# A change to a kernel

A Trainium2 kernel in raw Bass. Each change is traced through the code before it is run; then its result is given, and at the end why.

## The inputs

From the reference program:

~~~python
kernel_name = 'mk_macaron_d1_jaxref_r8_08ded8'
~~~

The reference program's inputs, by name, type and shape:

~~~text
L0_attn_x: float32 [8, 512, 256]
L0_attn_w_q: float32 [256, 2048]
L0_attn_w_kv: float32 [256, 1024]
L0_attn_w_dense: float32 [2048, 256]
L0_ffn_sim_matrix: float32 [256, 16]
L0_ffn_gates: float32 [16]
L0_ffn_q_proj: float32 [16, 256, 128]
L0_ffn_k_proj: float32 [16, 256, 128]
L0_ffn_v_proj: float32 [16, 256, 128]
L0_ffn_o_proj: float32 [16, 128, 256]
~~~

## The kernel

This version passes the check below. Parts that the changes do not touch are left out, as marked.

~~~python
import math
from contextlib import ExitStack
import concourse.bass as bass
from concourse import mybir
ALU = mybir.AluOpType
ACT = mybir.ActivationFunctionType
AX = mybir.AxisListType
F32 = mybir.dt.float32
F32R = mybir.dt.float32r
BF16 = mybir.dt.bfloat16
F16 = mybir.dt.float16
P = 128
B, SEQ, C = 8, 512, 256
CK = C // P
QT = SEQ // P
TILES = B * QT
E, H = 16, 128
HEADS, GROUPS, D = 16, 4, 128
# ... lines 19 to 21 left out
SCALE = float(H) ** -0.5
MASKED = -1e30
BIGGEST = 3e38
QKV = 3 * H
OG = E // 2
WIDE = QKV + 2 * E
# ... lines 28 to 35 left out
def reach(eng, sem, value):
    if not isinstance(value, int) or value > 0:
        eng.wait_ge(sem, value)
def settle(eng):
    eng.nop(nofuse=True)
# ... lines 41 to 46 left out
HL = 2
K_COLS = GROUPS * D
Q_COLS = 1024
EARLY = 8
LATE = 4
class AttentionWeights:
    def __init__(self, nc, ctx, w_q, w_kv, w_dense):
# ... lines 54 to 61 left out
        self.loaded = [ctx.enter_context(nc.semaphore(f"aw_loaded{i}")) for i in range(EARLY)]
        self.hi = ctx.enter_context(nc.semaphore("aw_hi"))
        self.lo = ctx.enter_context(nc.semaphore("aw_lo"))
# ... lines 65 to 79 left out
    def parts(self, n, dst=None, stage=None):
        _, name, k, col, width = self.pieces[n]
        dst = self.early[name] if dst is None else dst
        if n < EARLY:
            stage = self.small[:, n] if n < LATE else self.big[:, n - LATE]
        else:
            stage = stage[:, (n - EARLY) % (LATE - 1)]
        return stage[:, 0:width], dst[:, 0, k, col:col + width], dst[:, 1, k, col:col + width]
    def wait_loaded(self, eng, n):
        eng.wait_ge(self.loaded[n % EARLY], 16 * (n // EARLY + 1))
# ... lines 90 to 93 left out
    def split_lo(self, dve, n, dst=None, stage=None):
        raw, hi, lo = self.parts(n, dst, stage)
        dve.wait_ge(self.hi, n + 1)
        dve.tensor_tensor(lo, raw, as_f32(hi), ALU.subtract).then_inc(self.lo, 1)
class Constants:
    def __init__(self, nc, ctx, m):
        def sb(n, shape):
            return ctx.enter_context(nc.sbuf_tensor(n, shape, F32))
        def sem(n):
            return ctx.enter_context(nc.semaphore(n))
        self.m = m
        self.sim = sb("sim", [P, CK, E])
        self.sq = sb("sim_sq", [P, CK, E])
        self.norm = sb("sim_norm", [P, E])
        self.rnorm = sb("sim_rnorm", [P, E])
        self.simn = sb("sim_unit", [P, CK, E])
        self.gate = sb("gate_rows", [P, E])
        self.loaded, self.filled, self.squared = sem("const_loaded"), sem("const_filled"), sem("sim_squared")
        self.summed, self.copied, self.clamped = sem("sim_summed"), sem("sim_copied"), sem("sim_clamped")
        self.powered, self.unit = sem("sim_powered"), sem("sim_unit_ready")
        self.hi, self.lo = sem("sim_hi_ready"), sem("sim_lo_ready")
        self.gexp, self.gsum = sem("gate_exp_ready"), sem("gate_sum_ready")
    def load(self, sp, sim_matrix, gates):
        sp.dma_start(self.sim[:], sim_matrix.rearrange("(k p) e -> p k e", p=P)).then_inc(self.loaded, 16)
        sp.dma_start(self.gate[:], gates.partition_broadcast(P)).then_inc(self.loaded, 16)
    def fill(self, pool, ones):
        m, filled = self.m, self.filled
# ... lines 121 to 137 stand in the diff
        pool.wait_ge(self.clamped, 1)
        pool.tensor_tensor(self.rnorm[:], self.norm[:], self.m.power[:, 0:E], ALU.pow).then_inc(self.powered, 1)
    def sums(self, pe, sums, ones):
        pe.wait_ge(self.filled, 1)
        pe.wait_ge(self.squared, 1)
        for k in range(CK):
            last = pe.matmul(sums, ones, self.sq[:, k], start=(k == 0), stop=(k == CK - 1))
        last.then_inc(self.summed, 1)
    def squares(self, dve):
        dve.wait_ge(self.loaded, 32)
        dve.tensor_tensor(self.sq[:], self.sim[:], self.sim[:], ALU.mult).then_inc(self.squared, 1)
    def sigmoids(self, dve):
        dve.wait_ge(self.gexp, 1)
        dve.tensor_scalar(self.gate[:], self.gate[:], 1.0, None, ALU.add).then_inc(self.gsum, 1)
# ... lines 152 to 156 left out
    def units(self, dve):
        dve.wait_ge(self.powered, 1)
        for k in range(CK):
            last = dve.tensor_tensor(self.simn[:, k], self.sim[:, k], self.rnorm[:], ALU.mult)
        last.then_inc(self.unit, 1)
    def split_lo(self, dve):
        dve.wait_ge(self.unit, 1)
        dve.wait_ge(self.hi, CK)
        for k in range(CK):
            last = dve.tensor_tensor(self.m.simw[:, k, E:2 * E], self.simn[:, k], as_f32(self.m.simw[:, k, 0:E]),
                                     ALU.subtract)
        last.then_inc(self.lo, 1)
    def gate_exps(self, act):
        act.wait_ge(self.loaded, 32)
        act.activation(self.gate[:], self.gate[:], ACT.Exp, scale=-1.0).then_inc(self.gexp, 1)
    def split_hi(self, act):
        act.wait_ge(self.unit, 1)
        for k in range(CK):
            act.activation(self.m.simw[:, k, 0:E], self.simn[:, k], ACT.Copy).then_inc(self.hi, 1)
def ffn_slots(eng, slot):
    for T in range(TILES + 2):
# ... lines 178 to 188 left out
def ffn(nc, m, name, aw, sim_matrix, gates, q_proj, k_proj, v_proj, o_proj, x_in, out):
    with ExitStack() as ctx:
        def sb(n, shape, dt=F32):
            return ctx.enter_context(nc.sbuf_tensor(f"{name}_{n}", shape, dt))
        def ps(n):
            return ctx.enter_context(nc.psum_tensor(f"{name}_{n}", [P, 512], F32))
        def sem(n):
            return ctx.enter_context(nc.semaphore(f"{name}_{n}"))
        def mix_half(e, half):
            if e == 0 and half == 0:
                return wm[:, 0:CK * WIDE].rearrange("p (k n) -> p k n", k=CK)[:, :, 0:QKV]
            at = CK * WIDE + (2 * e + half - 1) * CK * QKV
# ... lines 201 to 203 left out
        at = nc.sbuf_base
        wm = sb("mix_weights", [P, CK * WIDE + (2 * E - 1) * CK * QKV], F32R)
        wo = sb("out_weights", [P, OG, 2, 2 * C], F32R)
        stage_mix = nc.alloc_sbuf_tensor_at(f"{name}_mix_stage", [P, STAGE_MIX, CK * QKV], F32,
                                            offset=nc.sbuf_base - 4 * OG * 2 * 2 * C)
        stage_out = sb("out_stage", [P, STAGE_OUT, 2 * C])
# ... lines 210 to 212 left out
        rstd = sb("ln_rstd", [P, 2])
        y = sb("y", [P, 2, C])
        y_sq = sb("y_squares", [P, C])
# ... lines 216 to 218 left out
        yT = sb("yT", [P, 2, 2, C], F32R)
# ... lines 220 to 237 left out
        g_rsum = sb("gate_rsum", [P, 1])
        w = sb("w", [P, QT, E])
        w_out = sb("w_out", [P, 2, E])
        acc = sb("mix_sums", [P, 2, 2, QKV])
        qkv = sb("qkv", [P, QKV])
# ... lines 243 to 249 stand in the diff
        p_rsum = sb("prob_rsum", [P, 1])
        pT = sb("probT", [P, QT, 2, P], F32R)
        av_half = sb("av_half", [P, P])
        av = sb("av", [P, P])
        avT = sb("avT", [P, 2, 2, P], F32R)
        odd = sb("out_odd", [P, 2, C])
# ... lines 256 to 258 left out
        sc = ps("scores")
        pt = ps("probs_av")
        const = Constants(nc, ctx, m) if aw else None
        if aw:
            aw.place(nc, at, stage_out)
        if const:
            x_first, x_rest = [sem(f"x_first{i}") for i in range(3)], sem("x_rest")
        mix_loaded, out_loaded = m.mix_loaded, m.out_loaded
        w_hi, w_lo, w_lo_pool = m.w_hi, m.w_lo, m.w_lo_pool
        nth = 0 if const else 1
        stats_done, mv_done, var_done, rstd_done = sem("stats"), sem("mv"), sem("var_eps"), sem("rstd")
        y_done, ss_done, ss_min_done, rn_done = sem("y"), sem("y_ss"), sem("y_ss_min"), sem("y_rn")
        yT_tr, yT_hi, yT_lo = sem("yT_tr"), sem("yT_hi"), sem("yT_lo")
        sim_in, head_ready, dot_read, logit_done, top_done = sem("sim_in"), sem("head_rdy"), sem("dot_read"), sem("logit"), sem("top")
        pool_gate, key_top_done, g_exp_done = sem("pool_gate"), sem("key_top"), sem("g_exp")
        kept_done, rsum_done, w_done, w_out_done = sem("kept"), sem("g_rsum"), sem("w"), sem("w_out")
# ... lines 275 to 281 stand in the diff
        x_merged = sem("x_merged")
        if out is not None:
            stored = sem("stored")
        block = ctx.enter_context(nc.Block())
        def staged(eng, n):
# ... lines 287 to 300 left out
        def last_tile_past(eng, size):
            eng.wait_ge(mix_ready, (E - 1) * (TILES - 1) + -(-size // (8 * CK * QKV)) - 1)
        def early_split_hi(act, n):
            last_tile_past(act, aw.end[aw.pieces[n][1]] - at)
            aw.split_hi(act, n)
        def weight_halves(n):
            if n < E:
                return (stage_mix[:, n % STAGE_MIX, :].rearrange("p (k n) -> p k n", k=CK), mix_half(n, 0),
# ... lines 309 to 318 left out
        def _(sp):
            def load_x(sp, sem, t0, t1):
                sp.dma_start(m.x[:, t0:t1, :], x_rows[:, t0:t1, :]).then_inc(sem, 16)
# ... lines 322 to 358 left out
            if aw:
                for n in range(EARLY):
# ... lines 361 to 365 left out
                    src, _, _, _, width = aw.pieces[n]
                    raw = aw.parts(n)[0]
                    sp.dma_start(raw, src).then_inc(aw.loaded[n % EARLY], 16)
            if out is not None:
# ... lines 370 to 374 left out
                sp.wait_ge(stored, 16 * B)
        @block.tensor
        def _(pe):
# ... lines 378 to 392 left out
            def transpose_y(T, t):
# ... lines 394 to 397 left out
                for k in range(CK):
                    last = pe.transpose(tr[:, k * P:(k + 1) * P], y[:, t % 2, k * P:(k + 1) * P], m.ident[:])
                last.then_inc(yT_tr, 1)
            def mix_first(T, t):
# ... lines 402 to 406 left out
                reach(pe, mix_done, E * (T - 1) + 1)
                n = 0
                for k in range(CK):
                    for h, wh in ((0, 0), (0, 1), (1, 0)):
                        moving = mix_half(0, 1)[:, k] if wh else gate_columns(slice(0, WIDE))[:, k]
                        width = QKV if wh else WIDE
                        last = pe.matmul(head[:, 0:width], yT[:, t % 2, h, k * P:(k + 1) * P], moving,
                                         start=(n == 0), stop=(n == 3 * CK - 1))
                        n += 1
                last.then_inc(head_ready, 1)
            def mix(T, t, e):
# ... lines 418 to 420 left out
                bank = ring[mix_bank(T, e)]
                n = 0
                for k in range(CK):
                    for h, wh in ((0, 0), (1, 0), (0, 1)):
                        last = pe.matmul(bank[:, 0:QKV], yT[:, t % 2, h, k * P:(k + 1) * P], mix_half(e, wh)[:, k],
                                         start=(n == 0), stop=(n == 3 * CK - 1))
                        n += 1
                last.then_inc(mix_ready, 1)
            def transpose_qk(T, t):
                pe.wait_ge(merged, 2 * T + 1)
                pe.wait_ge(yT_lo, (T + 3) if inside(T + 2, 0) else TILES)
                for i in range(2):
                    last = pe.transpose(tr[:, i * P:(i + 1) * P], qkv[:, i * H:(i + 1) * H], m.ident[:])
                last.then_inc(qk_tr, 1)
            def scores(T, t):
                n = (t + 1) * P
                pe.wait_ge(qk_hi, T + 1)
# ... lines 438 to 445 stand in the diff
                for j in range(t + 1):
                    last = pe.transpose(pt[:, j * P:(j + 1) * P], prob[:, j * P:(j + 1) * P], m.ident[:])
                last.then_inc(pt_tr, 1)
            def attend(T, t):
                pe.wait_ge(pt_hi, T + 1)
                pe.wait_ge(pt_lo, T + 1)
                pe.wait_ge(v_lo, T + 1)
                for j in range(t + 1):
                    for half in range(2):
                        last = pe.matmul(pt[:, 0:2 * P], v[:, j, half], pT[:, j].rearrange("p h q -> p (h q)"),
                                         start=(j == 0 and half == 0), stop=(j == t and half == 1))
                last.then_inc(av_ready, 1)
            def project(T, t, g, bank):
# ... lines 459 to 463 left out
                for i, (h, wh) in enumerate(((0, 0), (1, 0), (0, 1))):
                    last = pe.matmul(bank[:], avT[:, t % 2, h], wo[:, g, wh], start=(i == 0), stop=(i == 2))
                last.then_inc(out_ready, 1)
            def slot(T, t):
                for e in range(E):
# ... lines 469 to 478 left out
                    if e == 6 and inside(T, 1):
                        scores(T - 1, (t + 3) % QT)
                    if e == 9 and inside(T, 1):
                        transpose_probs(T - 1, (t + 3) % QT)
                    if e == 12 and inside(T, 1):
# ... lines 484 to 490 stand in the diff
        @block.vector
        def _(dve):
            def ln_stats(T, t):
                if const and isinstance(T, int) and T < QT:
                    dve.wait_ge(x_first[min(T, 2)], 16)
                elif const:
                    dve.wait_ge(x_rest, 16 * (B - 1))
                dve.bn_stats(stats[:, t % 2], tile_of(m.x, T)).then_inc(stats_done, 1)
            def ln_aggregate(T, t):
                dve.wait_ge(stats_done, T + 1)
                reach(dve, var_done, T - 1)
                settle(dve)
                dve.bn_aggr(mv[:, t % 2], stats[:, t % 2]).then_inc(mv_done, 1)
            def ln_apply(T, t):
                dve.wait_ge(rstd_done, T + 1)
                reach(dve, yT_tr, T - 1)
                reach(dve, ss_done, T - 1)
                dve.tensor_scalar(y[:, t % 2], tile_of(m.x, T), mv[:, t % 2, 0:1], rstd[:, t % 2:t % 2 + 1],
                                  ALU.subtract, ALU.mult).then_inc(y_done, 1)
            def split_y(T, t):
                dve.wait_ge(yT_hi, T + 1)
                dve.tensor_tensor(yT[:, t % 2, 1], tr[:, 0:C], as_f32(yT[:, t % 2, 0]), ALU.subtract).then_inc(yT_lo, 1)
            def gate_dot(T, t):
# ... lines 514 to 516 left out
                dve.tensor_tensor(dot[:], head[:, QKV:QKV + E], dot[:], ALU.add).then_inc(dot_read, 1)
            def gate_logit(T, t):
                dve.wait_ge(dot_read, T + 1)
                dve.wait_ge(rn_done, T + 1)
                reach(dve, pool_gate, 9 * T)
                dve.scalar_tensor_tensor(logit[:], dot[:], y_rn[:, t % 2:t % 2 + 1], m.sig[:],
                                         ALU.mult, ALU.subtract).then_inc(logit_done, 1)
            def gate_top(T, t):
                dve.wait_ge(logit_done, 3 * T + 2)
                settle(dve)
# ... lines 527 to 531 left out
            def gate_kept(T, t):
                dve.wait_ge(pool_gate, 9 * T + 9)
                dve.wait_ge(g_exp_done, T + 1)
                dve.tensor_tensor(g_kept[:], g_exp[:], chosen[:], ALU.mult).then_inc(kept_done, 1)
            def gate_sum(T, t):
                dve.wait_ge(kept_done, T + 1)
                dve.tensor_reduce(g_sum[:], g_kept[:], AX.X, ALU.add).then_inc(logit_done, 1)
# ... lines 539 to 541 left out
            def gate_weights(T, t):
                dve.wait_ge(rsum_done, T + 1)
                dve.tensor_scalar(w[:, t], g_kept[:], g_rsum[:, 0:1], None, ALU.mult).then_inc(w_done, 1)
            def sum_mix(T, t, e):
                into = acc[:, t % 2, e % 2]
                bank = ring[mix_bank(T, e)] if e else head
                if e == 0:
                    dve.wait_ge(w_done, T + 1)
                if e < 2:
                    reach(dve, merged, 2 * T - 2)
# ... lines 552 to 557 left out
                if e < 2:
                    dve.tensor_scalar(into, bank[:, 0:QKV], w[:, t, e:e + 1], None, ALU.mult).then_inc(mix_done, 1)
                else:
                    dve.scalar_tensor_tensor(into, bank[:, 0:QKV], w[:, t, e:e + 1], into,
                                             ALU.mult, ALU.add).then_inc(mix_done, 1)
            def sum_output(T, t, g, bank):
# ... lines 564 to 571 left out
                dve.scalar_tensor_tensor(x, bank[:, 0:C], wt[:, 2 * g:2 * g + 1], x, ALU.mult, ALU.add)
                if g == 0:
                    dve.tensor_scalar(odd[:, t % 2], bank[:, C:2 * C], wt[:, 1:2], None, ALU.mult).then_inc(out_done, 1)
                else:
                    dve.scalar_tensor_tensor(odd[:, t % 2], bank[:, C:2 * C], wt[:, 2 * g + 1:2 * g + 2], odd[:, t % 2],
                                             ALU.mult, ALU.add).then_inc(out_done, 1)
            def split_qk(T, t):
                dve.wait_ge(qk_hi, T + 1)
# ... lines 580 to 589 stand in the diff
                dve.tensor_tensor(pT[:, 0:t + 1, 1], pt[:, 0:n].rearrange("p (j q) -> p j q", q=P),
                                  as_f32(pT[:, 0:t + 1, 0]), ALU.subtract).then_inc(pt_lo, 1)
            def prob_rsum(T, t):
                dve.wait_ge(exp_done, T + 1)
                dve.reciprocal(p_rsum[:], p_sum[:]).then_inc(p_rsum_done, 1)
            def output_weights(T, t):
                dve.wait_ge(p_rsum_done, T + 1)
                dve.tensor_scalar(w_out[:, t % 2], w[:, t], p_rsum[:, 0:1], 0.5, ALU.mult, ALU.mult).then_inc(w_out_done, 1)
            def sum_av(T, t):
                dve.wait_ge(av_ready, T + 1)
                dve.tensor_copy(av_half[:], pt[:, P:2 * P]).then_inc(av_half_done, 1)
                reach(dve, av_lo, T)
                dve.wait_ge(av_half_done, T + 1)
                dve.tensor_tensor(av[:], pt[:, 0:P], av_half[:], ALU.add).then_inc(av_done, 1)
            def split_weights(n):
                if n in ON_POOL:
                    return
                raw, hi, lo = weight_halves(n)
                hi_done(dve, n)
                dve.tensor_tensor(lo, raw, as_f32(hi), ALU.subtract).then_inc(w_lo, 1)
# ... lines 610 to 668 left out
            if const:
                const.units(dve)
            split_y(0, 0)
            if const:
                const.split_lo(dve)
# ... lines 674 to 689 left out
        def _(act):
            def y_squares(T, t):
                act.wait_ge(y_done, T + 1)
                reach(act, ss_min_done, T - 1)
                reach(act, ss_done, T)
                act.activation(y_sq[:], y[:, t % 2], ACT.Square, accum_out=y_ss[:, t % 2:t % 2 + 1]).then_inc(ss_done, 1)
            def split_y(T, t):
                act.wait_ge(yT_tr, T + 1)
                act.activation(yT[:, t % 2, 0], tr[:, 0:C], ACT.Copy).then_inc(yT_hi, 1)
            def split_qk(T, t):
                act.wait_ge(qk_tr, T + 1)
                act.activation(qT[:, 0], tr[:, 0:P], ACT.Copy)
                act.activation(kT[:, t, 0], tr[:, P:2 * P], ACT.Copy).then_inc(qk_hi, 1)
            def gate_exp(T, t):
                act.wait_ge(pool_gate, 9 * T + 3)
                reach(act, kept_done, T)
# ... lines 706 to 715 stand in the diff
                act.wait_ge(pt_tr, T + 1)
                act.activation(pT[:, 0:t + 1, 0], pt[:, 0:n].rearrange("p (j q) -> p j q", q=P), ACT.Copy).then_inc(pt_hi, 1)
            def split_weights(n):
                raw, hi, lo = weight_halves(n)
                staged(act, n)
# ... lines 721 to 724 left out
            def slot(T, t):
                for e in range(E):
# ... lines 727 to 740 left out
                    if aw and T == TILES - 1 and e >= E - LATE:
                        early_split_hi(act, e - (E - LATE))
                    if aw and T == TILES and e < EARLY - LATE:
                        early_split_hi(act, LATE + e)
            if const:
                const.gate_exps(act)
            y_squares(0, 0)
            split_y(0, 0)
            if const:
                const.split_hi(act)
                act.wait_ge(const.lo, 1)
            act.activation(gate_columns(slice(QKV, WIDE)), as_f32(m.simw[:]), ACT.Copy).then_inc(sim_in, 1)
# ... lines 753 to 759 left out
        def _(pool):
            def ln_rstd(T, t):
                pool.wait_ge(mv_done, T + 1)
                reach(pool, rstd_done, T)
                settle(pool)
                pool.tensor_scalar(var_eps[:], mv[:, t % 2, 1:2], LN_EPS, None, ALU.add).then_inc(var_done, 1)
                pool.wait_ge(var_done, T + 1)
                reach(pool, y_done, T - 1)
                pool.tensor_tensor(rstd[:, t % 2:t % 2 + 1], var_eps[:], m.power[:, 0:1], ALU.pow).then_inc(rstd_done, 1)
# ... lines 769 to 776 left out
            def gate_choice(T, t):
# ... lines 778 to 783 left out
                pool.tensor_scalar(neg_max[:], top[:, 0:1], 0.0, -1.0, ALU.max, ALU.mult).then_inc(pool_gate, 1)
                pool.tensor_scalar(gated[:], logit[:], 0.0, None, ALU.max).then_inc(pool_gate, 1)
                pool.tensor_scalar(at_second[:], logit[:], top[:, 1:2], None, ALU.is_ge)
                pool.tensor_scalar(at_first[:], logit[:], top[:, 0:1], None, ALU.is_ge).then_inc(pool_gate, 1)
                pool.wait_ge(pool_gate, n + 4)
                pool.tensor_tensor(at_rank[:], at_second[:], m.rank[:], ALU.mult).then_inc(pool_gate, 1)
                pool.wait_ge(pool_gate, n + 5)
                pool.tensor_tensor(key[:], at_rank[:], at_first[:], ALU.add).then_inc(pool_gate, 1)
                pool.tensor_scalar(active[:], logit[:], 0.0, None, ALU.is_gt).then_inc(pool_gate, 1)
            def gate_chosen(T, t):
# ... lines 794 to 797 left out
                pool.tensor_scalar(fallback[:], key[:], key_top[:, 1:2], idle[:, 0:1], ALU.is_ge, ALU.mult).then_inc(pool_gate, 1)
                pool.wait_ge(pool_gate, n + 8)
                pool.tensor_tensor(chosen[:], fallback[:], active[:], ALU.add).then_inc(pool_gate, 1)
            def merge_qkv(T, t):
# ... lines 802 to 804 left out
                pool.tensor_tensor(qkv[:, 0:2 * H], a[:, 0, 0:2 * H], a[:, 1, 0:2 * H], ALU.add).then_inc(merged, 1)
                reach(pool, v_lo, T)
                pool.tensor_tensor(qkv[:, 2 * H:], a[:, 0, 2 * H:], a[:, 1, 2 * H:], ALU.add).then_inc(merged, 1)
# ... lines 808 to 819 left out
            def merge_x(T, t):
                pool.wait_ge(out_done, OG * T + OG)
                x = tile_of(m.x, T)
                pool.tensor_tensor(x, x, odd[:, t % 2], ALU.add).then_inc(x_merged, 1)
            def split_weights(n):
                raw, hi, lo = weight_halves(n)
                hi_done(pool, n)
                pool.tensor_tensor(lo, raw, as_f32(hi), ALU.subtract).then_inc(w_lo_pool, 1)
            def slot(T, t):
# ... lines 829 to 835 left out
                if inside(T, -2):
                    ln_rstd(T + 2, nn)
# ... lines 838 to 851 left out
            if const:
                const.fill(pool, odd[:, 0, 0:P])
            ln_rstd(0, 0)
            if const:
                const.inverse_norm(pool)
            y_rnorm(0, 0)
            ln_rstd(1, 1)
# ... lines 859 to 862 left out
PT_STEP = 3 * P
PT_COLS = 13 * P
LAST_LAG = 3
PROB_SCALE = 2.0 ** 15
PROB_AT = (0, P, 3 * P, 6 * P)
# ... lines 868 to 882 stand in the diff
    n = [i for i, (uh, up, _) in enumerate(USES) if (uh, up) == (h, place)][0]
    return len(PROLOGUE) + ITEM_USES * b + n
def use_of(b, what):
    if what in NEXT_ITEM:
        return len(PROLOGUE) + ITEM_USES * (b - 1) + [w for _, _, w in USES].index(what) if not (
            isinstance(b, int) and b == 0) else PROLOGUE.index(what)
    return len(PROLOGUE) + ITEM_USES * b + [w for _, _, w in USES].index(what)
def attention_slots(slot):
    def run(eng):
        for b in range(B):
            for h in range(HEADS):
                slot(b, h)
        for h in range(LAST_LAG):
            slot(B, h)
# ... lines 897 to 899 left out
def unit(b, h, lag):
    item, head = (b, h - lag) if h >= lag else (b - 1, h - lag + HEADS)
    number = item * HEADS + head
    if isinstance(b, int) and not 0 <= number < B * HEADS:
        return None
    return item, head, number
def attention(nc, m, aw):
    with ExitStack() as ctx:
        def sb(n, shape, dt=F32):
            return ctx.enter_context(nc.sbuf_tensor(f"attn_{n}", shape, dt))
        def ps(n):
            return ctx.enter_context(nc.psum_tensor(f"attn_{n}", [P, 512], F32))
        def sem(n):
            return ctx.enter_context(nc.semaphore(f"attn_{n}"))
        kT = nc.alloc_sbuf_tensor_at("attn_kT", [P, GROUPS, HL, SEQ], F32R, offset=nc.sbuf_base)
        sb("early_space", [P, aw.words()])
        wk, wv, wq = aw.early["wk"], aw.early["wv"], aw.early["wq"]
        wd = sb("wd", [P, HL, 1, HEADS * C], F32R)
# ... lines 918 to 920 left out
        rstd = sb("ln_rstd", [P, QT])
        z = sb("z", [P, QT, C])
        zT = sb("zT", [P, HL, CK, SEQ], F32R)
        v = sb("v", [P, QT, HL, K_COLS], F32R)
        qT = sb("qT", [P, 2, HL, SEQ], F32R)
# ... lines 926 to 932 stand in the diff
        turned = sb("turned", [P, 2, HL * PROB_COLS], F16)
        stage = nc.alloc_sbuf_tensor_at("attn_dense_stage", [P, LATE - 1, Q_COLS], F32, offset=nc.sbuf_base)
        pT = sb("probsT", [P, HL, PT_COLS], F32R)
        cT = sb("ctxT", [P, 2, HL, SEQ], F32R)
        pj = [ps(f"projections{i}") for i in range(2)]
        sc = [ps(f"scores{i}") for i in range(QT - 1)]
# ... lines 939 to 945 stand in the diff
        t_landed, t_cast = [sem(f"turned{i}") for i in range(QT // 2)], sem("probsT")
        c_ready, c_hi, c_lo = sem("c_ready"), sem("c_hi"), sem("c_lo")
        d_ready, x_added = sem("d_ready"), sem("x_added")
        block = ctx.enter_context(nc.Block())
# ... lines 950 to 958 stand in the diff
                return bank[:], kT[:, what[1], 0], kT[:, what[1], 1]
            pair, j = what[1:]
            at = slice(pair * 2 * D, (pair + 1) * 2 * D)
            return bank[:, 0:2 * D], v[:, j, 0, at], v[:, j, 1, at]
        def prob_halves(i):
            at = HL * PROB_AT[i]
            return prob[:, at:at + HL * (i + 1) * P]
        def prob_half(half, i):
            return prob_halves(i).rearrange("p (j h k) -> p j h k", h=HL, k=P)[:, :, half]
        def landed(n, i):
            at = HL * PROB_AT[i]
            return turned[:, n % 2, at:at + HL * (i + 1) * P]
        def pair_of(i):
            return i // 2
        def pair_columns(buffer, pair):
            at, to = HL * PROB_AT[2 * pair], HL * (PROB_AT[2 * pair + 1] + (2 * pair + 2) * P)
            return buffer[:, at:to]
# ... lines 976 to 978 left out
        def scores_bank(i):
            return sc[turn_of(i) % (QT - 1)]
        def done_of(n, i):
            return QT * n + turn_of(i) + 1
        def has_projection(b, h, what):
            return not (isinstance(b, int) and (b == B or (b == B - 1 and h >= 14 and what in NEXT_ITEM)))
        @block.sync
        def _(sp):
            for n in range(EARLY, EARLY + LATE):
                if n == EARLY + LATE - 1:
                    sp.wait_ge(aw.lo, EARLY + 1)
                sp.dma_start(aw.parts(n, wd, stage)[0].rearrange("p (h c) -> p h c", c=C),
                             aw.pieces[n][0]).then_inc(aw.loaded[n % EARLY], 16)
            for n in range(B * HEADS):
                for pair in (1, 0):
                    sp.wait_ge(p_lo, done_of(n, 2 * pair))
                    reach(sp, t_cast, done_of(n - 2, 2 * pair))
                    sp.dma_start_transpose(pair_columns(turned[:, n % 2], pair).rearrange("p (j q) -> p j q", q=P),
                                           pair_columns(prob, pair)).then_inc(t_landed[pair], 16)
        @block.tensor
        def _(pe):
            def product(out_ap, stationary, moving, first, last):
                for n, (a, c) in enumerate(((0, 0), (1, 0), (0, 1))):
                    mm = pe.matmul(out_ap, stationary(a), moving(c), start=first and n == 0, stop=last and n == 2,
                                   skip_group_check=True)
                return mm
            def project(b, n, what):
# ... lines 1006 to 1017 stand in the diff
                else:
                    pair, j = what[1:]
                    for k in range(CK):
                        mm = product(bank[:, 0:2 * D], lambda a: zT[:, a, k, j * P:(j + 1) * P],
                                     lambda c: wv[:, c, k, pair * 2 * D:(pair + 1) * 2 * D], k == 0, k == CK - 1)
                mm.then_inc(pj_ready, 1)
            def scores(u, i):
                b, h, n = u
                if i == QT - 1:
                    pe.wait_ge(pj_lo, use_of(b, ("q", h)) + 1)
                    pe.wait_ge(pj_lo, use_of(b, ("k", h // PER)) + 1)
                reach(pe, s_max, done_of(n, QT - 1) if i == 0 else done_of(n - 1, 0 if i == QT - 1 else i))
                width = max(i + 1, 2) * P
                product(scores_bank(i)[:, 0:width], lambda a: qT[:, h % 2, a, i * P:(i + 1) * P],
                        lambda c: kT[:, h // PER, c, 0:width], True, True).then_inc(s_ready, 1)
            def attend(u):
                b, h, n = u
                pe.wait_ge(t_cast, QT * n + QT)
                if h == 0:
                    pe.wait_ge(pj_lo, use_of(b, ("v", 0, QT - 1)) + 1)
                if h == HEADS // 2:
                    pe.wait_ge(pj_lo, use_of(b, ("v", 1, QT - 1)) + 1)
                if n == 0:
                    pe.wait_ge(zeroed, HL)
                reach(pe, c_lo, n)
                g = h // PER
                for j in range(QT):
                    q0 = min(j, 2)
                    at = j * PT_STEP + q0 * P
                    mm = product(cx[:, q0 * P:SEQ], lambda a: v[:, j, a, g * D:(g + 1) * D],
                                 lambda c: pT[:, c, at:at + SEQ - q0 * P], j == 0, j == QT - 1)
                mm.then_inc(c_ready, 1)
            def dense(u, half):
# ... lines 1051 to 1053 left out
                if n == 0:
                    pe.wait_ge(aw.lo, EARLY + LATE)
                if h == 0:
                    reach(pe, x_added, 2 * b - 1 + half)
                for t in (2 * half, 2 * half + 1):
                    mm = product(dn[half][:, (t % 2) * C:(t % 2 + 1) * C], lambda a: cT[:, h % 2, a, t * P:(t + 1) * P],
                                 lambda c: wd[:, c, 0, h * C:(h + 1) * C], h == 0 and t % 2 == 0, h == HEADS - 1)
                if h == HEADS - 1:
                    mm.then_inc(d_ready, 1)
            def slot(b, h):
                now, last = unit(b, h, 0), unit(b, h, LAST_LAG)
                def place(p):
                    what = projections(h).get(p)
                    if what and has_projection(b, h, what):
                        project(b + 1 if h >= 14 and what in NEXT_ITEM else b, use_index(b, h, p), what)
                if last:
                    attend(last)
# ... lines 1071 to 1073 left out
                place("B")
# ... lines 1075 to 1077 left out
                place("C")
                if last:
                    dense(last, 0)
                place("D")
                if last:
                    dense(last, 1)
                place("E")
                place("F")
            for n, what in enumerate(PROLOGUE):
# ... lines 1087 to 1089 left out
        def _(dve):
            def layer_norm(b, t):
                T = b * QT + t
                dve.bn_stats(stats[:, t], tile_of(m.x, T)).then_inc(stats_done, 1)
                dve.wait_ge(stats_done, T + 1)
                reach(dve, var_done, T - QT + 1)
                settle(dve)
                dve.bn_aggr(mv[:, t], stats[:, t]).then_inc(mv_done, 1)
            def layer_norm_apply(b, t):
# ... lines 1099 to 1105 stand in the diff
                raw, hi, lo = use_halves(n, what)
                dve.wait_ge(pj_hi, n + 1)
                if what[0] == "q":
                    dve.scalar_tensor_tensor(lo, raw, SCALE, as_f32(hi), ALU.mult, ALU.subtract).then_inc(pj_lo, 1)
                else:
                    dve.tensor_tensor(lo, raw, as_f32(hi), ALU.subtract).then_inc(pj_lo, 1)
# ... lines 1112 to 1123 stand in the diff
                _, h, n = u
                dve.wait_ge(e_done, done_of(n, i))
                half = slice(i, i + 2)
                dve.reciprocal(p_rsum[:, h % 2, half], p_sum[:, h % 2, half]).then_inc(r_done, 1)
                dve.wait_ge(r_done, 4 * n + 3 - i)
                dve.tensor_scalar(p_factor[:, h % 2, half], p_rsum[:, h % 2, half], PROB_SCALE, None,
                                  ALU.mult).then_inc(r_done, 1)
            def split_probs(u, i):
                _, h, n = u
                dve.wait_ge(p_hi, done_of(n, i))
                at, width = PROB_AT[i], (i + 1) * P
                dve.scalar_tensor_tensor(prob_half(1, i), expo[:, at:at + width].rearrange("p (j k) -> p j k", k=P),
                                         p_factor[:, h % 2, i:i + 1], prob_half(0, i),
                                         ALU.mult, ALU.subtract).then_inc(p_lo, 1)
            def split_context(u):
                _, h, n = u
                dve.wait_ge(c_hi, n + 1)
                dve.scalar_tensor_tensor(cT[:, h % 2, 1], cx[:], 1.0 / PROB_SCALE, as_f32(cT[:, h % 2, 0]),
                                         ALU.mult, ALU.subtract).then_inc(c_lo, 1)
            def add_to_x(b):
                for half in range(2):
# ... lines 1145 to 1147 left out
                    dve.tensor_tensor(x, x, dn[half][:], ALU.add).then_inc(x_added, 1)
            def slot(b, h):
                now, prev, last = unit(b, h, 0), unit(b, h, 1), unit(b, h, LAST_LAG)
# ... lines 1151 to 1191 left out
        def _(act):
            def split(n, what):
                raw, hi, _ = use_halves(n, what)
                act.wait_ge(pj_ready, n + 1)
                act.activation(hi, raw, ACT.Copy, scale=SCALE if what[0] == "q" else 1.0).then_inc(pj_hi, 1)
            def exponential(u, i):
                _, h, n = u
                act.wait_ge(s_max, done_of(n, i))
                at, width = PROB_AT[i], (i + 1) * P
                act.activation(expo[:, at:at + width], expo[:, at:at + width], ACT.Exp, bias=s_bias[:, h % 2, i:i + 1],
                               scale=-1.0, accum_out=p_sum[:, h % 2, i:i + 1]).then_inc(e_done, 1)
            def split_probs(u, i):
# ... lines 1204 to 1206 left out
                at, width = PROB_AT[i], (i + 1) * P
                act.activation(prob_half(0, i), expo[:, at:at + width].rearrange("p (j k) -> p j k", k=P), ACT.Copy,
                               scale=p_factor[:, h % 2, i:i + 1]).then_inc(p_hi, 1)
            def split_context(u):
                _, h, n = u
                act.wait_ge(c_ready, n + 1)
                act.activation(cT[:, h % 2, 0], cx[:], ACT.Copy, scale=1.0 / PROB_SCALE).then_inc(c_hi, 1)
            def slot(b, h):
                now, prev, last = unit(b, h, 0), unit(b, h, 1), unit(b, h, LAST_LAG)
# ... lines 1216 to 1230 left out
                place("C")
                if now:
                    exponential(now, 0)
                place("D")
                place("E")
                place("F")
                if b == 0 and h < 2:
                    for n in (EARLY + 2 * h, EARLY + 2 * h + 1):
                        aw.split_hi(act, n, wd, stage)
            for n, what in enumerate(PROLOGUE):
# ... lines 1241 to 1243 left out
        def _(pool):
            def ln_rstd(b, t):
                T = b * QT + t
                pool.wait_ge(mv_done, T + 1)
                reach(pool, rstd_done, T - QT + 1)
                settle(pool)
                pool.tensor_scalar(var_eps[:, t:t + 1], mv[:, t, 1:2], LN_EPS, None, ALU.add).then_inc(var_done, 1)
                pool.wait_ge(var_done, T + 1)
                reach(pool, z_done, T - QT + 1)
                pool.tensor_tensor(rstd[:, t:t + 1], var_eps[:, t:t + 1], m.power[:, 0:1], ALU.pow).then_inc(rstd_done, 1)
            def cast_turned(u, i):
                b, h, n = u
                pool.wait_ge(t_landed[pair_of(i)], 16 * (n + 1))
                reach(pool, c_ready, n)
                pool.tensor_copy(cast(i), landed(n, i).rearrange("p (j h q) -> p j h q", h=HL, q=P)).then_inc(t_cast, 1)
            def slot(b, h):
                u = unit(b, h, 2)
                if u:
                    if u[2] + 1 < B * HEADS:
                        pool.wait_ge(p_lo, done_of(u[2] + 1, 0))
                    for i in reversed(range(QT)):
# ... lines 1265 to 1277 stand in the diff
            attention_slots(slot)(pool)
def program(nc, inputs, out):
    x_in, w_q, w_kv, w_dense, sim_matrix, gates, q_proj, k_proj, v_proj, o_proj = inputs
    with ExitStack() as ctx:
        def sb(n, shape, dt=F32):
            return ctx.enter_context(nc.sbuf_tensor(n, shape, dt))
# ... lines 1284 to 1291 stand in the diff
        m.sig = sb("sigmoid_gates", [P, E])
        m.simw = sb("sim_weights", [P, CK, 2 * E], F32R)
        m.mix_loaded = [ctx.enter_context(nc.semaphore(f"mix_loaded{i}")) for i in range(MIX_IN_FLIGHT)]
        m.out_loaded = [ctx.enter_context(nc.semaphore(f"out_loaded{i}")) for i in range(OUT_IN_FLIGHT)]
        m.w_hi, m.w_lo, m.w_lo_pool = [ctx.enter_context(nc.semaphore(n)) for n in ("w_hi", "w_lo", "w_lo_pool")]
        m.aw = AttentionWeights(nc, ctx, w_q, w_kv, w_dense)
        ffn(nc, m, "ffn1", m.aw, sim_matrix, gates, q_proj, k_proj, v_proj, o_proj, x_in, None)
        attention(nc, m, m.aw)
# ... lines 1300 to 1302 left out
def kernel(**inputs):
# ... lines 1304 to 1313 left out
    out = nc.dram_tensor("out_0_dram", (B, SEQ, C), F32, kind="ExternalOutput").ap()
# ... lines 1315 to 1317 left out
~~~

## The check

Each version is built for the chip and then run in the instruction-level simulator with its race detector on. The run must end, and the outputs must be finite and agree with the reference within bounds. A version can fail by a data race, a semaphore race, a deadlock, NaN or inf, wrong values, a read of memory that it has not written, or a refusal by the build. The simulator fills memory that was never written with NaN and refuses most reads of bytes that still belong to an earlier tile.

## Change 1, to the kernel above

~~~diff
--- before.py
+++ after.py
@@ -121,17 +121,15 @@
         pool.memset(ones, 1.0).then_inc(filled, 1)
         pool.memset(m.power[:], -0.5).then_inc(filled, 1)
         pool.memset(m.ident[:], 0.0).then_inc(filled, 1)
-        pool.memset(m.ident_bf[:], 0.0).then_inc(filled, 1)
-        pool.memset(m.mask[:], 0.0).then_inc(filled, 1)
+        pool.memset(m.causal[:], 0.0).then_inc(filled, 1)
         pool.iota(m.rank_i[:], pattern=[[-1, E]], base=E, channel_multiplier=0).then_inc(filled, 1)
-        pool.wait_ge(filled, 6)
-        for ident in (m.ident, m.ident_bf):
-            pool.affine_select(out=ident[:], in_=ident[:], compare_op=ALU.not_equal, fill=1.0, base=0,
-                               pattern=[[-1, P]], channel_multiplier=1).then_inc(filled, 1)
-        pool.affine_select(out=m.mask[:], in_=m.mask[:], compare_op=ALU.is_ge, fill=MASKED, base=0,
+        pool.wait_ge(filled, 5)
+        pool.affine_select(out=m.ident[:], in_=m.ident[:], compare_op=ALU.not_equal, fill=1.0, base=0,
+                           pattern=[[-1, P]], channel_multiplier=1).then_inc(filled, 1)
+        pool.affine_select(out=m.causal[:, SEQ - P:], in_=m.causal[:, SEQ - P:], compare_op=ALU.is_ge, fill=MASKED, base=0,
                            pattern=[[-1, P]], channel_multiplier=1).then_inc(filled, 1)
         pool.tensor_scalar(m.rank[:], m.rank_i[:], 1.0 / 64, None, ALU.mult).then_inc(filled, 1)
-        pool.wait_ge(filled, 10)
+        pool.wait_ge(filled, 8)
     def inverse_norm(self, pool):
         pool.wait_ge(self.copied, 1)
         pool.tensor_scalar(self.norm[:], self.norm[:], NORM_MIN ** 2, None, ALU.max).then_inc(self.clamped, 1)
@@ -243,7 +241,6 @@
         qT = sb("qT", [P, 2, P], F32R)
         kT = sb("kT", [P, QT, 2, P], F32R)
         v = sb("v", [P, QT, 2, H], F32R)
-        s_max = sb("score_neg_max", [P, 1])
         s_bias = sb("score_bias", [P, 1])
         prob = sb("prob", [P, SEQ])
         p_sum = sb("prob_sum", [P, 1])
@@ -275,7 +272,7 @@
         mix_ready, mix_done, out_ready, out_done = sem("mix_rdy"), sem("mix_done"), sem("out_rdy"), sem("out_done")
         merged, v_hi, v_lo = sem("merged"), sem("v_hi"), sem("v_lo")
         qk_tr, qk_hi, qk_lo = sem("qk_tr"), sem("qk_hi"), sem("qk_lo")
-        scores_ready, smax_done, sbias_done, exp_done = sem("scores_rdy"), sem("smax"), sem("sbias"), sem("exp")
+        scores_ready, sbias_done, exp_done = sem("scores_rdy"), sem("sbias"), sem("exp")
         p_rsum_done = sem("p_rsum")
         pt_tr, pt_hi, pt_lo, av_ready = sem("pt_tr"), sem("pt_hi"), sem("pt_lo"), sem("av_rdy")
         av_half_done, av_done, av_hi, av_lo = sem("av_half"), sem("av"), sem("av_hi"), sem("av_lo")
@@ -438,8 +435,8 @@
                 pe.wait_ge(qk_lo, T + 1)
                 out_ap = sc[:, 0:n].rearrange("p (j k) -> p j k", k=P)
                 for i, (h, kh) in enumerate(((0, 0), (1, 0), (0, 1))):
-                    pe.matmul(out_ap, qT[:, h], kT[:, 0:t + 1, kh], start=(i == 0), stop=False)
-                pe.matmul(sc[:, t * P:n], m.ident_bf[:], m.mask[:], start=False, stop=True).then_inc(scores_ready, 1)
+                    last = pe.matmul(out_ap, qT[:, h], kT[:, 0:t + 1, kh], start=(i == 0), stop=(i == 2))
+                last.then_inc(scores_ready, 1)
             def transpose_probs(T, t):
                 pe.wait_ge(exp_done, T + 1)
                 reach(pe, av_done, T)
@@ -484,7 +481,7 @@
                         attend(T - 1, (t + 3) % QT)
             if const:
                 const.sums(pe, sc[:, 0:E], odd[:, 0, 0:P])
-                pe.wait_ge(const.filled, 10)
+                pe.wait_ge(const.filled, 8)
             transpose_y(0, 0)
             mix_first(0, 0)
             ffn_slots(pe, slot)
@@ -580,10 +577,12 @@
                 dve.tensor_tensor(qT[:, 1], tr[:, 0:P], as_f32(qT[:, 0]), ALU.subtract)
                 dve.tensor_tensor(kT[:, t, 1], tr[:, P:2 * P], as_f32(kT[:, t, 0]), ALU.subtract).then_inc(qk_lo, 1)
             def score_max(T, t):
+                n = (t + 1) * P
                 dve.wait_ge(scores_ready, T + 1)
-                dve.tensor_reduce(s_max[:], sc[:, 0:(t + 1) * P], AX.X, ALU.max).then_inc(smax_done, 1)
-                dve.wait_ge(smax_done, T + 1)
-                dve.tensor_scalar(s_bias[:], s_max[:], -SCALE, None, ALU.mult).then_inc(sbias_done, 1)
+                reach(dve, pt_tr, T)
+                settle(dve)
+                dve.tensor_tensor_reduce(prob[:, 0:n], sc[:, 0:n], m.causal[:, SEQ - n:], -SCALE, BIGGEST,
+                                         ALU.add, ALU.min, s_bias[:]).then_inc(sbias_done, 1)
             def split_probs(T, t):
                 n = (t + 1) * P
                 dve.wait_ge(pt_hi, T + 1)
@@ -706,10 +705,9 @@
                 act.activation(g_exp[:], gated[:], ACT.Exp, bias=neg_max[:, 0:1]).then_inc(g_exp_done, 1)
             def exponentials(T, t):
                 n = (t + 1) * P
-                act.wait_ge(scores_ready, T + 1)
                 act.wait_ge(sbias_done, T + 1)
                 reach(act, p_rsum_done, T)
-                act.activation(prob[:, 0:n], sc[:, 0:n], ACT.Exp, bias=s_bias[:, 0:1], scale=SCALE,
+                act.activation(prob[:, 0:n], prob[:, 0:n], ACT.Exp, bias=s_bias[:, 0:1], scale=-1.0,
                                accum_out=p_sum[:, 0:1]).then_inc(exp_done, 1)
             def split_probs(T, t):
                 n = (t + 1) * P
@@ -868,15 +866,15 @@
 PROB_COLS = 10 * P
 def projections(h):
     if h == 14:
-        return {"B": ("q", 15), "C": ("z", 0), "D": ("z", 1), "E": ("z", 2), "F": ("z", 3)}
+        return {"B": ("q", 15), "C": ("z", 0), "E": ("z", 1)}
     if h == 15:
         return {"C": ("q", 0), "E": ("k", 0)}
-    extra = {0: {"C": ("v", 0, 0), "D": ("v", 0, 1), "E": ("v", 0, 2)}, 1: {"C": ("v", 0, 3)}, 2: {"E": ("k", 1)},
-             3: {"E": ("v", 1, 0)}, 4: {"E": ("v", 1, 1)}, 5: {"E": ("v", 1, 2)}, 6: {"E": ("v", 1, 3)},
-             7: {"E": ("k", 2)}, 11: {"E": ("k", 3)}}
+    extra = {0: {"C": ("v", 0, 0)}, 1: {"C": ("v", 0, 1)}, 2: {"C": ("v", 0, 2), "E": ("v", 0, 3)}, 3: {"C": ("k", 1)},
+             4: {"E": ("v", 1, 0)}, 5: {"E": ("v", 1, 1)}, 6: {"E": ("v", 1, 2)}, 7: {"C": ("k", 2)},
+             8: {"E": ("v", 1, 3)}, 11: {"C": ("k", 3)}}
     return {"B": ("q", h + 1)} | extra.get(h, {})
-PROLOGUE = [("z", 0), ("z", 1), ("z", 2), ("z", 3), ("q", 0), ("k", 0)]
-NEXT_ITEM = [("z", 0), ("z", 1), ("z", 2), ("z", 3), ("q", 0), ("k", 0)]
+PROLOGUE = [("z", 0), ("z", 1), ("q", 0), ("k", 0)]
+NEXT_ITEM = [("z", 0), ("z", 1), ("q", 0), ("k", 0)]
 USES = [(h, place, what) for h in range(HEADS) for place, what in sorted(projections(h).items())]
 ITEM_USES = len(USES)
 def use_index(b, h, place):
@@ -926,7 +924,6 @@
         s_bias = sb("score_neg_max", [P, 2, QT])
         p_sum = sb("prob_sum", [P, 2, QT])
         p_rsum = sb("prob_rsum", [P, 2, QT])
-        causal = sb("causal_row", [P, SEQ], BF16)
         expo = sb("exponentials", [P, PROB_COLS])
         p_factor = sb("prob_factor", [P, 2, QT])
         prob = sb("probs", [P, HL * PROB_COLS], F16)
@@ -939,7 +936,7 @@
         cx = ps("ctx")
         dn = [ps("dense0"), ps("dense1")]
         stats_done, mv_done, var_done, rstd_done, z_done = sem("stats"), sem("mv"), sem("var_eps"), sem("rstd"), sem("z")
-        zeroed, causal_done = sem("zeroed"), sem("causal")
+        zeroed = sem("zeroed")
         pj_ready, pj_hi, pj_lo = sem("pj_ready"), sem("pj_hi"), sem("pj_lo")
         s_ready, s_max, e_done, r_done = sem("s_ready"), sem("s_max"), sem("exp"), sem("rsum")
         p_hi, p_lo = sem("prob_hi"), sem("prob_lo")
@@ -950,9 +947,8 @@
         def use_halves(n, what):
             bank = pj[n % 2]
             if what[0] == "z":
-                t = what[1]
-                return (bank[:, 0:C].rearrange("p (k n) -> p k n", k=CK), zT[:, 0, :, t * P:(t + 1) * P],
-                        zT[:, 1, :, t * P:(t + 1) * P])
+                at = slice(what[1] * 2 * P, (what[1] + 1) * 2 * P)
+                return bank[:].rearrange("p (k n) -> p k n", k=CK), zT[:, 0, :, at], zT[:, 1, :, at]
             if what[0] == "q":
                 return bank[:], qT[:, what[1] % 2, 0], qT[:, what[1] % 2, 1]
             if what[0] == "k":
@@ -1006,12 +1002,13 @@
                 reach(pe, pj_lo, n - 1)
                 bank = pj[n % 2]
                 if what[0] == "z":
-                    t = what[1]
-                    pe.wait_ge(z_done, b * QT + t + 1)
-                    for k in range(CK):
-                        mm = pe.transpose(bank[:, k * P:(k + 1) * P], z[:, t, k * P:(k + 1) * P], m.ident[:])
+                    for t in (2 * what[1], 2 * what[1] + 1):
+                        pe.wait_ge(z_done, b * QT + t + 1)
+                        for k in range(CK):
+                            at = (k * 2 + t % 2) * P
+                            mm = pe.transpose(bank[:, at:at + P], z[:, t, k * P:(k + 1) * P], m.ident[:])
                 elif what[0] in "qk":
-                    pe.wait_ge(pj_lo, use_of(b, ("z", QT - 1)) + 1)
+                    pe.wait_ge(pj_lo, use_of(b, ("z", 1)) + 1)
                     w, col = (wq, what[1] * D) if what[0] == "q" else (wk, what[1] * D)
                     for k in range(CK):
                         mm = product(bank[:], lambda a: w[:, a, k, col:col + D], lambda c: zT[:, c, k], k == 0, k == CK - 1)
@@ -1099,7 +1096,7 @@
                 T = b * QT + t
                 dve.wait_ge(rstd_done, T + 1)
                 if not (isinstance(b, int) and b == 0):
-                    dve.wait_ge(pj_ready, use_of(b - 1, ("z", t)) + 1)
+                    dve.wait_ge(pj_ready, use_of(b - 1, ("z", t // 2)) + 1)
                 dve.tensor_scalar(z[:, t], tile_of(m.x, T), mv[:, t, 0:1], rstd[:, t:t + 1],
                                   ALU.subtract, ALU.mult).then_inc(z_done, 1)
             def split(n, what):
@@ -1112,12 +1109,10 @@
             def score_max(u, i):
                 _, h, n = u
                 dve.wait_ge(s_ready, QT * n + turn_of(i) + 1)
-                if n == 0:
-                    dve.wait_ge(causal_done, 2)
                 reach(dve, p_lo, done_of(n - 1, i))
                 settle(dve)
                 at, width = PROB_AT[i], (i + 1) * P
-                dve.tensor_tensor_reduce(expo[:, at:at + width], scores_bank(i)[:, 0:width], causal[:, SEQ - width:],
+                dve.tensor_tensor_reduce(expo[:, at:at + width], scores_bank(i)[:, 0:width], m.causal[:, SEQ - width:],
                                          -1.0, BIGGEST, ALU.add, ALU.min,
                                          s_bias[:, h % 2, i:i + 1]).then_inc(s_max, 1)
             def prob_rsum(u, i):
@@ -1265,13 +1260,6 @@
                         cast_turned(u, i)
                 if 8 <= h < 12 and not (isinstance(b, int) and b >= B - 1):
                     ln_rstd(b + 1, h - 8)
-            pool.memset(causal[:], 0.0).then_inc(causal_done, 1)
-            pool.wait_ge(causal_done, 1)
-            pool.affine_select(out=causal[:, SEQ - P:], in_=causal[:, SEQ - P:], compare_op=ALU.is_ge, fill=MASKED, base=0,
-                               pattern=[[-1, P]], channel_multiplier=1).then_inc(causal_done, 1)
-            for t in range(QT):
-                ln_rstd(0, t)
-            pool.wait_ge(aw.lo, EARLY + LATE)
             for half in range(HL):
                 at = 3 * PT_STEP + 2 * P
                 pool.memset(as_f32(pT[:, half, at:at + P]), 0.0).then_inc(zeroed, 1)
@@ -1284,8 +1272,7 @@
         m = Resident()
         m.x = sb("x", [P, TILES, C])
         m.ident = sb("ident", [P, P])
-        m.ident_bf = sb("ident_bf", [P, P], BF16)
-        m.mask = sb("causal_mask", [P, P], BF16)
+        m.causal = sb("causal_row", [P, SEQ], BF16)
         m.power = sb("power", [P, E])
         m.rank_i = sb("rank_i", [P, E], mybir.dt.int32)
         m.rank = sb("rank", [P, E])
~~~

### Trace

1. Hunks in order.
 - `fill`: `ident_bf` and `mask` go; `m.causal` [P, 512] BF16 comes; the `filled` waits change from 6/10 to 5/8.
 - FFN buffers and semaphores: `s_max` and `smax_done` go.
 - FFN `scores`: three matmuls into `sc`, no mask matmul; `stop` on i == 2.
 - PE prologue waits `filled` 8.
 - FFN `score_max`: `tensor_tensor_reduce` from `sc` and `m.causal` into `prob` and `s_bias`.
 - FFN `exponentials`: in place on `prob`, scale -1.
 - `projections`, `PROLOGUE`, `NEXT_ITEM`: z in two units of two tiles; v and k moved.
 - Attention `causal` and `causal_done` go.
 - `use_halves`, `project`, `layer_norm_apply`: paired z in banks `pj`.
 - Attention `score_max` reads `m.causal`, one wait less.
 - Attention Pool prologue loses the causal fill, `ln_rstd(0, t)` for four t, and `pool.wait_ge(aw.lo, EARLY + LATE)`.
 - `program`: `ident_bf` and `mask` replaced by `causal`.

2. `filled` count. Memsets of ones, power, ident and causal plus the iota give 5, matching `pool.wait_ge(filled, 5)`. Two selects and the rank `tensor_scalar` give 8, matching both final waits. Consumers in left-out lines cannot be checked.

3. Space. Per partition, 256 + 256 bytes of bf16 go and 1024 come for the whole program; attention drops its own 1024. Growth in the FFN is about 0.5 KiB, less `s_max`. Small, no sum made.

4. Is `m.causal` complete before DVE reads it? PE passes `pe.wait_ge(filled, 8)` before any FFN score matmul, and DVE waits `scores_ready`. The chain Pool → PE → DVE closes it. Columns: t = 0 takes 384..511, the triangle; t = 1 takes 256..511, zeros then triangle; t = 3 takes all 512. Each places the triangle on the diagonal block.

5. FFN softmax values. The first output is -SCALE·(s + mask), the minimum is -SCALE·max. `exp(-prob + s_bias)` is exp(SCALE·s - SCALE·max), as wanted. Masked entries hold about +8.8e28, negated before Exp, so they give 0 and stay finite. The operands are one PSUM and one SBUF tensor, legal for VectorE; the Trainium skill's PSUM page forbids only two PSUM tensor inputs.

6. Does the new `prob` write meet an earlier reader? For T = 5, DVE waits `pt_tr` ≥ 5, meaning PE has finished transposing tile 4's `prob`, which itself followed `exp_done` ≥ 5. That covers `prob` and `s_bias`. For `sc`, tile 5's matmuls follow `transpose_probs(4)`, which waited on `exp_done` ≥ 5, which followed `sbias_done` ≥ 5, so DVE has left the bank. Closed. Removing the final mask matmul leaves start on i = 0 and stop on i = 2: a complete group.

7. Paired z. Columns (k·2 + t%2)·P: z0 has t = 0 at 0 and 256, t = 1 at 128 and 384. `rearrange("p (k n) -> p k n", k=CK)` gives n = 256, matching `at` = 0..255 for unit 0 and 256..511 for unit 1. Exactly one 2 KiB bank. `t // 2` in `layer_norm_apply` names the unit that reads z[t]. The `q`/`k` wait on `("z", 1)` is the last unit.

8. Schedule. k1 is made at h = 3 for head 4; k2 at 7 for 8; k3 at 11 for 12. v(0,3) at (2, E) precedes the first attend, slot 3. v(1,3) at (8, E) precedes attend of head 8, slot 11. Overwrites: v pair 0 is rewritten from slot 0, while attends of the previous item's heads 13..15 in slots 0..2 use groups 3, in pair 1. zT is overwritten from (14, C), after q15 at (14, B). No conflict. DVE's own placement lines are left out.

9. Attention Pool prologue: who now increments `rstd_done` for item 0? `ln_rstd` is Pool-local, and the Pool body is printed from its definition to the end. The only remaining call is `ln_rstd(b + 1, h - 8)`, which starts with tiles 4..7 at b = 0, h = 8. DVE's `layer_norm_apply(0, 0)` has `dve.wait_ge(rstd_done, T + 1)`, value 1. Without it no `z_done`, and PE's `pe.wait_ge(z_done, b * QT + t + 1)` for the first PROLOGUE unit never passes.

10. Can Pool reach h = 8 anyway? `unit(0, 2, 2)` is head 0, so slot 2 executes `pool.wait_ge(p_lo, done_of(1, 0))`, at least 5, which needs scores, which need q, k and z. Pool stops at slot 2; the four increments never come. A hang is certain if the run gets that far.

11. What did `pool.wait_ge(aw.lo, EARLY + LATE)` guard? `stage` is allocated at `nc.sbuf_base` without `sb`, and the next `pT = sb("probsT", ...)` takes the same base; the same idiom lays `early_space` over `kT`. `stage` is 3·1024·4 = 12288 bytes, three slots of 4096. `pT` is 2·1664·4 = 13312 bytes. The memset starts at column 3·384 + 256 = 1408: half 0 covers bytes 5632..6143, inside stage slot 1 (4096..8191); half 1 covers (1664 + 1408)·4 = 12288..12799, just past the stage.

12. When is slot 1 written? SP's first loop runs n = 8, 9, 10 with no wait; only n = 11 waits on `aw.lo`. Piece n = 9 uses (9 - 8) % 3 = 1. The dense matrix has 16·256 = 4096 columns over LATE = 4 pieces, so width 1024 and the whole slot. Is there any order against Pool's memset? Pool's first instruction in the block is now that memset, with no wait; SP's first loop waits on nothing from Pool. The DMA write and the memset write bytes 5632..6143 unordered. Both come after the FFN, but are not ordered against each other. ACT's `aw.split_hi` of n = 9 and DVE's subtraction would read those bytes as well.

13. Which is met first? Both accesses of step 12 occur at the very start of the attention block and depend on nothing missing. The hang of steps 9 and 10 shows only once every engine has stopped, after those DMAs have landed. With the race detector on, the unordered pair should be reported before the stall. The FFN changes ahead of it close. The forecast is a data race on the dense stage under `pT`, with the missing item-0 `ln_rstd` as a certain hang behind it.

Verdict before the run: it fails with a data race (chance of passing: 2 in 100).

### Result

The version failed with a data race.

~~~text
RaceCondition: Single-core race (core 0)
WRITE(attn_dense_stage_12379) without proper synchronization with prior op WRITE(attn_probsT) which is Pool instruction #691, but this WRITE is only synchronized with Pool instructions through #690. The current op is SDMA packets on HWDGE queue of SP (qSPDynamicHW) engines 0,1,2,3,4,5,6,7,8,9,10,11,12,13,14,15 (#77 on engine 0).
Prior Instruction I-29203 :  PL Memset out=[dt.float32@attn_probsT_set+1408:[[3328, 128], [1, 128]]] mode=Const constant=0  update:S[attn_zeroed]++1
Current Instruction I-12384 :  SP DMACopy out=[dt.float32@attn_dense_stage_12379_set+1024:[[3072, 128], [256, 4], [1, 256]]] in=[dt.float32@in_L0_attn_w_dense_dram_set+131072:[[256, 128], [32768, 4], [1, 256]]] queue=qSPDynamicHW mode=Copy oob_is_err=True cce_op=AluOpType.bypass single_packet=False ant_dge_precooked=True  update:S[aw_loaded1]+=16
~~~

## Trying a fix

Step 12 found it: the Pool memset at `attn_probsT` +1408 is unordered against piece 9's DMA at `attn_dense_stage` +1024 (byte 4096, `aw_loaded1`). The deleted `aw.lo` wait must return, with step 9's missing item-0 `ln_rstd` calls before it.

~~~diff
--- before.py
+++ after.py
@@ -1261,4 +1261,7 @@
                 if 8 <= h < 12 and not (isinstance(b, int) and b >= B - 1):
                     ln_rstd(b + 1, h - 8)
+            for t in range(QT):
+                ln_rstd(0, t)
+            pool.wait_ge(aw.lo, EARLY + LATE)
             for half in range(HL):
                 at = 3 * PT_STEP + 2 * P
~~~

At `aw.lo` 12 the staged pieces have landed and been split, so the memset follows every use of the stage. The four `ln_rstd` calls precede that wait, so the projections it may depend on can start. The shared causal row, its counts and the paired z buffers close on paper, and `ITEM_USES` is 30, still even for the two banks. The risk is the left-out DVE slot order against the moved z units. Chance of passing: 88 in 100.

The patched version passed the check.

The run confirms that the restored wait orders the memset and that the four calls bring the first item through; it tested neither alone, nor their order, and the patched version was not run on a chip. The patch cures both faults. It gives up the memset's freedom to run before the dense weights are split, and the removal of these three lines. That the calls must precede the wait can be read from printed lines: `split_lo` waits for `self.hi`, and ACT reaches `aw.split_hi` of the staged pieces only after `exponential(now, 0)`, which waits for `s_max` and so for the first item's z, q and k. The place of DVE's own `split_lo` calls is left out.

## Why change 1 failed

`alloc_sbuf_tensor_at(..., offset=nc.sbuf_base)` reserves nothing, so writes through `stage` and through `pT` need a semaphore order wherever their bytes overlap. That follows from the code and the message. Before the change, Pool's wait for `aw.lo` at 12 gave it.

The second fault was bound to follow: a wait needs a producer for the first item too, and item 0's four `rstd_done` increments came from the deleted `ln_rstd(0, t)` calls.

A chip would likely be harmed (not run). The Trainium skill's overview page calls unsynchronised access to the same memory a real hazard. This version would also stall for want of the item-0 `ln_rstd` calls; with those in place, if the DMA lands last, weights stay in the block that `attend` reads as zeros at j = 3. If the memset lands after the DMA and before the splits read the slot, part of `wd` is zero.

The trace in hindsight. Steps 11 and 12 decided it, and their offsets hold against the message.

The second fault of steps 9 and 10, the missing `ln_rstd(0, t)`, was not reached by the failing run. The patched version restores those four calls and passes, so no run showed the stall itself; it rests on the code.

The ordering after the FFN in step 12 rests on the builder; the message's Pool sync through #690 fits it. The calls in DVE's slots and prologue were left out, so steps 8 and 9 lean partly on unseen lines. The patched version's pass clears the FFN and projection changes under the check, together and not one by one.

To carry over. When a change removes a block of prologue code along with its buffer setup, list each wait in it and find which later memory it guarded, including tensors placed by `alloc_sbuf_tensor_at` under a following allocation. Also check that each semaphore that block incremented still has a producer for the first item.
